# Moving the last two batch-6 input chunks to other buffers and earlier loads, and reordering the kernel's tail on TensorE and VectorE

A Trainium2 kernel in raw Bass, reviewed for correctness before it was run.

## The reference

~~~python
import numpy as np
import jax
import jax.numpy as jnp
def _softmax(x, axis=-1):
    return jax.nn.softmax(x, axis=axis)
def _gelu(x):
    return jax.nn.gelu(x, approximate=True)
def _silu(x):
    return jax.nn.silu(x)
def _sigmoid(x):
    return jax.nn.sigmoid(x)
def _layernorm(x, axis=-1, eps=1e-05):
    m = jnp.mean(x, axis=axis, keepdims=True)
    v = jnp.var(x, axis=axis, keepdims=True)
    return (x - m) / jnp.sqrt(v + eps)
def _scatter_add(tgt, idx, src, axis=0):
    return tgt.at[idx].add(src)
def _segment_sum(src, seg, n):
    return jax.ops.segment_sum(src, seg, n)
kernel_name = 'mk_cond_resid_d2_seqx_r2_b4e9fa'
def setup_inputs(seed: int=0):
    np.random.seed(seed)
    _w = jnp.asarray
    def _rec_inputs():
        import jax
        import jax.numpy as jnp
        _rk = jax.random.key(seed)
        x = -0.0002928 + 1 * jax.random.normal(jax.random.fold_in(_rk, 1), (8, 512, 512), jnp.float32)
        _lenS = 512 - jax.random.randint(jax.random.fold_in(_rk, 7), (8,), 0, max(1, 512 // 4) + 1, jnp.int32)
        _lenS2 = 512 - jax.random.randint(jax.random.fold_in(_rk, 8), (8,), 0, max(1, 512 // 4) + 1, jnp.int32)
        cond_256 = -0.106481 + 1.03144 * jax.random.normal(jax.random.fold_in(_rk, 12), (8, 128), jnp.float32)
        _validS = jnp.arange(512)[None, :] < _lenS[:, None]
        _validS2 = jnp.arange(512)[None, :] < _lenS2[:, None]
        _causal = jnp.tril(jnp.ones((512, 512), dtype=bool))
        mask_SxS_bk1 = jnp.broadcast_to(_validS[0:1, :], (512, 512))
        return (x, cond_256, mask_SxS_bk1)
    x, cond_256, mask_SxS_bk1 = _rec_inputs()
    def _L0_cond_setup():
        import jax, jax.numpy as jnp
        import numpy as np
        EPS = 1e-06
        key = jax.random.key(seed)
        ks = jax.random.split(key, 8)
        B, S, E, C = (2, 1024, 512, 128)
        x = jax.random.normal(ks[0], (B, S, E), dtype=jnp.float32)
        mask = jnp.triu(jnp.ones((S, S), dtype=bool), k=1)
        conditioning = jax.random.normal(ks[1], (B, C), dtype=jnp.float32)
        sc = 1.0 / np.sqrt(E)
        Wq = jax.random.normal(ks[2], (E, E), dtype=jnp.float32) * sc
        Wk = jax.random.normal(ks[3], (E, E), dtype=jnp.float32) * sc
        Wv = jax.random.normal(ks[4], (E, E), dtype=jnp.float32) * sc
        Wo = jax.random.normal(ks[5], (E, E), dtype=jnp.float32) * sc
        rms_scale = jnp.ones((E,), dtype=jnp.float32)
        Wc = jax.random.normal(ks[6], (2 * E, C), dtype=jnp.float32) * 0.02
        bc = jax.random.normal(ks[7], (2 * E,), dtype=jnp.float32) * 0.02
        return {'x': x, 'mask': mask, 'conditioning': conditioning, 'Wq': Wq, 'Wk': Wk, 'Wv': Wv, 'Wo': Wo, 'rms_scale': rms_scale, 'Wc': Wc, 'bc': bc}
    _L0_cond_all = _L0_cond_setup()
    _L0_cond_in = {k: v for k, v in _L0_cond_all.items() if k in ('Wq', 'Wk', 'Wv', 'Wo', 'rms_scale', 'Wc', 'bc')}
    del _L0_cond_all
    def _L1_cond_setup():
        import jax, jax.numpy as jnp
        import numpy as np
        EPS = 1e-08
        def hamilton(q1, q2):
            w1, x1, y1, z1 = (q1[..., i, :] for i in range(4))
            w2, x2, y2, z2 = (q2[..., i, :] for i in range(4))
            w = w1 * w2 - x1 * x2 - y1 * y2 - z1 * z2
            x = w1 * x2 + x1 * w2 + y1 * z2 - z1 * y2
            y = w1 * y2 - x1 * z2 + y1 * w2 + z1 * x2
            z = w1 * z2 + x1 * y2 - y1 * x2 + z1 * w2
            return jnp.stack([w, x, y, z], axis=-2)
        def _normalize(q):
            return q / jnp.sqrt(jnp.sum(q * q, axis=0, keepdims=True) + EPS)
        key = jax.random.key(seed)
        k1, k2, k3, k4 = jax.random.split(key, 4)
        B, T, d_model = (4, 2048, 512)
        quat_dim = d_model // 4
        x = jax.random.normal(k1, (B, T, d_model), dtype=jnp.float32)
        q_left = jax.random.normal(k2, (4, quat_dim), dtype=jnp.float32)
        q_right = jax.random.normal(k3, (4, quat_dim), dtype=jnp.float32)
        spectral_gate = jax.random.uniform(k4, (1, 1, 1, quat_dim), dtype=jnp.float32)
        return {'x': x, 'q_left': q_left, 'q_right': q_right, 'spectral_gate': spectral_gate}
    _L1_cond_all = _L1_cond_setup()
    _L1_cond_in = {k: v for k, v in _L1_cond_all.items() if k in ('q_right', 'spectral_gate')}
    del _L1_cond_all
    return {'x': x, 'cond_256': cond_256, 'mask_SxS_bk1': mask_SxS_bk1, 'L0_cond_Wq': _L0_cond_in['Wq'], 'L0_cond_Wk': _L0_cond_in['Wk'], 'L0_cond_Wv': _L0_cond_in['Wv'], 'L0_cond_Wo': _L0_cond_in['Wo'], 'L0_cond_rms_scale': _L0_cond_in['rms_scale'], 'L0_cond_Wc': _L0_cond_in['Wc'], 'L0_cond_bc': _L0_cond_in['bc'], 'L1_cond_q_right': _L1_cond_in['q_right'], 'L1_cond_spectral_gate': _L1_cond_in['spectral_gate']}
def reference(x, cond_256, mask_SxS_bk1, L0_cond_Wq, L0_cond_Wk, L0_cond_Wv, L0_cond_Wo, L0_cond_rms_scale, L0_cond_Wc, L0_cond_bc, L1_cond_q_right, L1_cond_spectral_gate):
    import jax
    import jax.numpy as jnp
    def _L0_cond_ref(x, mask, conditioning, Wq, Wk, Wv, Wo, rms_scale, Wc, bc):
        import jax, jax.numpy as jnp
        import numpy as np
        EPS = 1e-06
        B, S, E = x.shape
        H = 16
        D = E // H
        scale = D ** (-0.5)
        def proj(W):
            return (x @ W.T).reshape(B, S, H, D).transpose(0, 2, 1, 3)
        q, k, v = (proj(Wq), proj(Wk), proj(Wv))
        scores = jnp.einsum('bhsd,bhtd->bhst', q, k) * scale
        scores = jnp.where(mask[None, None, :, :], -jnp.inf, scores)
        attn = jax.nn.softmax(scores, axis=-1)
        out = jnp.einsum('bhst,bhtd->bhsd', attn, v)
        out = out.transpose(0, 2, 1, 3).reshape(B, S, E)
        out = out @ Wo.T
        rms = jnp.sqrt(jnp.mean(out * out, axis=-1, keepdims=True) + EPS)
        xn = out / rms * rms_scale
        mod = jax.nn.silu(conditioning) @ Wc.T + bc
        shift, sc = jnp.split(mod, 2, axis=-1)
        xn = xn * (1.0 + sc[:, None, :]) + shift[:, None, :]
        return xn
    def _L1_cond_ref(x, q_left, q_right, spectral_gate):
        import jax, jax.numpy as jnp
        import numpy as np
        EPS = 1e-08
        def hamilton(q1, q2):
            w1, x1, y1, z1 = (q1[..., i, :] for i in range(4))
            w2, x2, y2, z2 = (q2[..., i, :] for i in range(4))
            w = w1 * w2 - x1 * x2 - y1 * y2 - z1 * z2
            x = w1 * x2 + x1 * w2 + y1 * z2 - z1 * y2
            y = w1 * y2 - x1 * z2 + y1 * w2 + z1 * x2
            z = w1 * z2 + x1 * y2 - y1 * x2 + z1 * w2
            return jnp.stack([w, x, y, z], axis=-2)
        def _normalize(q):
            return q / jnp.sqrt(jnp.sum(q * q, axis=0, keepdims=True) + EPS)
        B, T, d_model = x.shape
        quat_dim = d_model // 4
        x_quat = x.reshape(B, T, 4, quat_dim)
        x_spectral = jnp.fft.fft(x_quat, axis=1)
        x_filtered = jnp.fft.ifft(x_spectral * spectral_gate, axis=1).real.astype(x.dtype)
        q_left_n = _normalize(q_left)
        q_right_n = _normalize(q_right)
        conj_sign = jnp.array([1.0, -1.0, -1.0, -1.0], dtype=x.dtype)[:, None]
        q_right_conj = q_right_n * conj_sign
        x_right = hamilton(x_filtered, q_right_conj)
        x_rotated = hamilton(q_left_n, x_right)
        return x_rotated.reshape(B, T, d_model)
    x = x + _L0_cond_ref(x, mask_SxS_bk1, cond_256, L0_cond_Wq, L0_cond_Wk, L0_cond_Wv, L0_cond_Wo, L0_cond_rms_scale, L0_cond_Wc, L0_cond_bc)
    x = x + _L1_cond_ref(x, cond_256, L1_cond_q_right, L1_cond_spectral_gate)
    return x
_drawn_inputs = setup_inputs
def setup_inputs(seed=0):
    import zlib
    import numpy as np
    out = dict(_drawn_inputs(seed))
    spreads = {'L0_cond_rms_scale': (1.0, 0.2)}
    factors = {'L0_cond_bc': 2.863}
    for name, (base, spread) in spreads.items():
        noise = np.random.default_rng([zlib.crc32(name.encode()), seed]).standard_normal(out[name].shape)
        drawn = base * np.exp(spread * noise) if base else spread * noise
        out[name] = jnp.asarray(drawn.astype(out[name].dtype))
    for name, factor in factors.items():
        out[name] = (out[name] * factor).astype(out[name].dtype)
    return out
~~~

## The kernel before

This version passed the check below.

Parts that the change does not touch are left out, as marked.

~~~python
from contextlib import ExitStack
import concourse.bass as bass
from concourse import mybir
ALU = mybir.AluOpType
ACT = mybir.ActivationFunctionType
AX_X = mybir.AxisListType.X
F32 = mybir.dt.float32
F32R = mybir.dt.float32r
BF16 = mybir.dt.bfloat16
U8 = mybir.dt.uint8
P = 128
B, S, E = 8, 512, 512
H, D = 16, 32
C = 128
KC = E // P
TC = S // P
HG = P // D
NG = H // HG
U = B * NG
TILES = TC * HG
N = U * TILES
RING, SLOTS = 12, HG + 1
EARLY = ((4, range(0, 3)), (5, range(3, 6)), (6, range(6, 9)))
EARLY_END = 9
SCORE_AHEAD, MASK_AHEAD, EXP_AHEAD = 7, 5, 2
SCORE_BANKS, TURN_BANKS = 3, 3
ALL, HALVES = tuple(range(TC)), ((0, 1), (2, 3))
GROUPS = [(u, ALL) for u in range(U - 2)] + [(u, half) for half in HALVES for u in (U - 2, U - 1)]
V = len(GROUPS)
ORDER = [(v, u, i, c) for v, (u, chunks) in enumerate(GROUPS) for i in range(HG) for c in chunks]
SIZE = [HG * len(chunks) for _, chunks in GROUPS]
FIRST = [sum(SIZE[:v]) for v in range(V + 1)]
KIND = ["early"] * NG + ["whole"] * (U - 2 - NG) + ["half"] * 4
GROUP_OF = {(u, c): v for v, (u, chunks) in enumerate(GROUPS) for c in chunks}
VALUES_AT = {"early": 1, "whole": 1, "half": 1}
INVERT_AT = {'early': 0, 'whole': 0, 'half': 0}
SPREAD_AT = {"half": 1}
SCALE_OUT_AT = {'early': 1, 'whole': 1, 'half': 2}
NORM_AT = {'early': 3, 'whole': 3, 'half': 4}
HI_AT = {"half": 6}
LO_AT = {'half': 6}
MASKS = {'early': (2, 1, 1, 0, 0, 3, 1, 1, 1, 0, 2, 1, 1, 1, 1, 0), 'whole': (2, 1, 1, 0, 0, 3, 1, 1, 1, 0, 2, 1, 1, 1, 1, 0), 'half': (0, 1, 2, 2, 1, 1, 1, 0)}
EXPS = {'early': (0, 5, 2, 0, 0, 0, 2, 0, 2, 1, 0, 0, 3, 1, 0, 0), 'whole': (0, 5, 2, 0, 0, 0, 2, 0, 2, 1, 0, 0, 3, 1, 0, 0), 'half': (0, 2, 1, 1, 1, 2, 0, 1)}
BY_ACT = {'early': '0101010101010101', 'whole': '0101010101010101', 'half': '01010011'}
BY_ACT = "".join(BY_ACT[kind] for kind in KIND)
HELD_AT = {c: [(c, at) for at in (3, 4, 4, 6, 6, 8, 9, 10, 10, 12, 13, 14)] for c in range(TC)}
HELD_OUT = {(c + 1, 1): c for c in range(TC)}
CHUNKS, LATE = TC * B - 3, (TC * B - 3, TC * B - 2, TC * B - 1)
POOL_GROUPS, LATE_X = V - 5, TC * (B - 1)
PROJECT_AT = {m: [(m + NG, at) for at in (3, 4, 4, 6, 6, 8, 9, 10, 10, 12, 13, 14)] for m in range(CHUNKS - 3)}
# ... lines 51 to 54 left out
LATE_SHIFTS = {V - 4: (V - 4 - NG,), V - 3: (V - 3 - NG, LATE_X), V - 2: (LATE_X + 1, LATE_X + 2), V - 1: (LATE_X + 3,)}
SQUARE = {(m + NG + 1, 0): m for m in range(CHUNKS - 1)} | {(V - 1, 2): CHUNKS - 1}
RESCALE = {(m + NG + 1, 1): m for m in range(CHUNKS - 1)} | {(V - 1, 2): CHUNKS - 1}
RESIDUAL = {(m + NG + 1, 1 if m < CHUNKS - 3 else 3): m for m in range(CHUNKS - 1)} | {(V - 1, 6): CHUNKS - 1}
WARM = 10
MASKED = 1e30
QSCALE = -float(D) ** -0.5
RMS_EPS, NORM_EPS = 1e-6, 1e-8
def f32(ap):
    return ap.bitcast(F32)
class Rows:
    def __init__(self, nc, ctx, scr):
        self.q = ctx.enter_context(nc.sbuf_tensor("q_rows", [P, 2, HG, S], F32R))
        self.k = ctx.enter_context(nc.sbuf_tensor("k_rows", [P, 2, HG, S], F32R))
        self.q_in = [ctx.enter_context(nc.semaphore(f"q_in{i}")) for i in range(2)]
        self.k_in = [ctx.enter_context(nc.semaphore(f"k_in{i}")) for i in range(2)]
        self.last_k_in = ctx.enter_context(nc.semaphore("last_k_in"))
# ... lines 72 to 81 left out
class Scores:
    def __init__(self, nc, ctx, rows, mask_bias, probs, score_ps):
        self.rows, self.mask_bias, self.probs, self.ps = rows, mask_bias, probs, score_ps
        self.den = ctx.enter_context(nc.sbuf_tensor("den", [P, 2, HG, TC], F32))
        self.least = ctx.enter_context(nc.sbuf_tensor("least", [P, 32], F32))
        self.scored, self.masked, self.exped, self.turned, self.inverted, self.spread, self.passed = [
            ctx.enter_context(nc.semaphore(n))
# ... lines 89 to 117 left out
class Kept:
    def __init__(self, nc, ctx):
        def sb(name, shape, dt):
            return ctx.enter_context(nc.sbuf_tensor(name, shape, dt))
# ... lines 122 to 125 left out
        self.v_in = [ctx.enter_context(nc.semaphore(f"v_in{i}")) for i in range(2)]
# ... lines 127 to 129 left out
def projections(nc, held, block, banks, xT, wT, scr, raw, setup, rows, scores, late, kept, done, wo_hi, wo_lo, mask,
                condT, cond, wcT, bc, rms_scale, q_right, gate, mod_scr, mask_bias, rot, ident):
    with ExitStack() as ctx:
        def sb(name, shape, dt):
            return ctx.enter_context(nc.sbuf_tensor(name, shape, dt))
        def sem(name):
            return held.enter_context(nc.semaphore(name))
# ... lines 137 to 173 left out
        w_in = [sem(f"w_in{i}") for i in range(2)]
        x_in = [sem(f"x_in{i}") for i in range(2)]
        first_w_in = [sem(f"first_w_in{k}") for k in range(KC)]
        first_x_in = [sem(f"first_x_in{k}") for k in range(KC)]
# ... lines 178 to 186 left out
        VT, QKT = TC, 2 * NG
        TASKS = VT + QKT
        W_ORDER = (2, 0, 1, 3)
        LOADED = 16 * 8
        @block.sync
        def _(sp):
            def load_x(b, p):
                sp.dma_start(x_raw[p], xT[b].rearrange("(k p) t -> p k t", p=P)).then_inc(x_in[p], 16)
            def load_w(n):
                sp.dma_start(w_raw[n % 2], wT[W_ORDER[n]].rearrange("(k p) e -> p k e", p=P)).then_inc(w_in[n % 2], 16)
# ... lines 197 to 211 left out
            sp.dma_start(rms8[:, :], rms_scale.partition_broadcast(B)).then_inc(loaded, 16)
            load_x(1, 1)
            sp.wait_ge(second_lo, KC)
            load_w(3)
# ... lines 216 to 223 left out
            def batch(b, p, more, unit=None):
                for c in range(TC) if unit != 1 else ():
                    store_v(b, c)
                if more:
                    if not (isinstance(b, int) and b == 0):
                        sp.wait_ge(x_lo_ready, b)
                    load_x(b + 2, p)
                for which in range(2):
                    if unit == 0 and which == 1:
# ... lines 233 to 261 left out
        def _(act):
# ... lines 263 to 265 left out
            def split_x(b, p):
                act.wait_ge(x_in[p], 8 * (b + p))
                if not (isinstance(b, int) and b < 2):
                    act.wait_ge(projected, TASKS * (b - 1))
                act.activation(x_hi[:, p], x_raw[p], ACT.Copy).then_inc(x_hi_ready, 1)
            def batch(b, p, more, first=False, last=False):
                tiles_of_v = 0 if last else VT
                for c in range(tiles_of_v):
                    act.wait_ge(projected, TASKS * b + c + 1)
# ... lines 275 to 279 left out
                for m in range(QKT):
# ... lines 281 to 283 left out
                    act.activation(qk_hi[m % 4], proj[:, m % 4, :], ACT.Copy,
                                   scale=QSCALE if m < NG else 1.0).then_inc(qk_hi_ready, 1)
                    if first and m == NG - 1:
                        act.wait_ge(loaded, LOADED)
                        act.activation(c_sig[:, :], cT[:, :], ACT.Exp, scale=-1.0).then_inc(sig_exp, 1)
                    if m == (NG if first else 1) and more:
                        split_x(b + 1, 1 - p)
                    for after, tiles in EARLY:
                        for n in tiles if last and m == after + 1 else ():
                            scores.exp(act, n)
            act.dma_start(x_raw[0][:, 0], xT[0, 0:P, :]).then_inc(first_x_in[0], 16)
# ... lines 295 to 308 left out
        def _(dve):
# ... lines 310 to 334 left out
            def batch(b, p, more, first=False, last=False):
                for m in range(QKT):
                    dve.wait_ge(qk_hi_ready, QKT * b + m + 1)
                    dve.scalar_tensor_tensor(qk_lo[m % 4], proj[:, m % 4, :], QSCALE if m < NG else 1.0,
                                             late[:, m % 4, :], ALU.mult, ALU.subtract).then_inc(qk_lo_ready, 1)
                    if first and m == NG - 1:
                        mask_and_gate()
                    if m == (NG if first else 1) and more:
                        split_x(b + 1, 1 - p)
                    if last and m == 0:
                        dve.wait_ge(rot_ready, 1)
                    for after, tiles in EARLY:
                        for n in tiles if last and m == after else ():
                            scores.mask(dve, n)
            dve.memset(mask_bias[:, 0, :], 1.0).then_inc(warm_set, 1)
# ... lines 350 to 372 left out
        def _(pe):
# ... lines 374 to 378 left out
            def first_values():
                for k in range(KC):
                    for way, hi_count, lo_count in ((0, 2, 0), (1, 2, 1), (2, 2, 2)) if k < KC - 1 else ():
                        pe.wait_ge(first_hi, 2 * k + hi_count)
                        if lo_count:
                            pe.wait_ge(first_lo, 2 * k + lo_count)
                        for c in range(VT):
                            x_part, w_part = x_lo if way == 2 else x_hi, w_lo if way == 1 else w_hi
                            pe.matmul(proj[:, c, :], x_part[:, 0, k, c * P:(c + 1) * P], w_part[2][:, k, :],
                                      start=(k == 0 and way == 0), stop=False)
# ... lines 389 to 403 left out
            def batch(b, p, first=False, last=False):
                if first:
                    first_values()
                if not first:
                    pe.wait_ge(x_lo_ready, b)
                for c in range(VT) if not (first or last) else ():
                    pe.wait_ge(qk_lo_ready, QKT * b - 4 + c + 1)
                    t = slice(c * P, (c + 1) * P)
                    passes(proj[:, c, :], lambda k: x_hi[:, p, k, t], lambda k: x_lo[:, p, k, t],
                           lambda k: w_hi[2][:, k, :], lambda k: w_lo[2][:, k, :])
                for m in range(QKT):
                    if m < 4 and last:
                        pe.wait_ge(qk_lo_ready, QKT * b - 4 + m + 1)
                    elif m < 4:
                        pe.wait_ge(v_copied, VT * b + m + 1)
                    else:
                        pe.wait_ge(qk_lo_ready, QKT * b + m - 3)
                    w = m // NG
# ... lines 422 to 426 left out
                    for after, tiles in EARLY:
                        for n in tiles if last and m == after else ():
                            if n == 0:
                                pe.wait_ge(mod_ready, 1)
# ... lines 431 to 444 left out
        def _(pool):
# ... lines 446 to 487 left out
            for k in range(4):
                to = rot if k == 0 else term
                for j in range(4):
                    last = pool.tensor_tensor(to[:, j], left[:, k], right[:, k, j, :].unsqueeze(1).to_broadcast([P, 4, C]),
# ... lines 492 to 498 left out
def attention(nc, held, block, banks, x, scr, rows, scores, late, late_x, kept, done, mod_scr, out, rot, ident, wo_hi,
              wo_lo):
    with ExitStack() as ctx:
        def sb(name, shape, dt=F32):
            return ctx.enter_context(nc.sbuf_tensor(name, shape, dt))
        def sem(name):
            return held.enter_context(nc.semaphore(name))
# ... lines 506 to 514 left out
        inv_T = sb("inv_T", [P, S])
        o_T = sb("o_T", [P, S])
        o_hi, o_lo, mod = kept.o_hi, kept.o_lo, kept.mod
        x_s = late[:, 4:6, :]
        scaled = sb("scaled", [P, E])
        junk = sb("junk", [P, E], BF16)
# ... lines 521 to 532 left out
        mod_in = [sem(f"mod_in{i}") for i in range(2)]
        x_in = [sem(f"xc_in{i}") for i in range(2)]
        stored = [sem(f"stored{i}") for i in range(2)]
        out_act, out_dve = sem("out_act"), sem("out_dve")
        scale_turned, scale_out = sem("scale_turned"), sem("scale_out")
        valued, normed = sem("valued"), sem("normed")
        o_hi_ready, o_ready = sem("o_hi_ready"), sem("o_ready")
        y_ready = sem("y_ready")
        squared = sem("squared")
# ... lines 542 to 547 left out
        paired = sem("paired")
        rotated = sem("rotated")
        PLACES = []
        for n, (v, u, i, c) in enumerate(ORDER):
# ... lines 552 to 555 left out
        PLACE = {what: at for at, what in enumerate(PLACES)}
        def by_act(n):
            return BY_ACT[n] == "1"
        def outs(eng, n):
            return BY_ACT[:n + 1].count("1" if eng == "act" else "0")
        def turn_bank(what, n):
            return turn_ps[PLACE[what, n] % TURN_BANKS]
        def bank_free(pe, what, n):
            at = PLACE[what, n] - TURN_BANKS
            kind, n = PLACES[at] if at >= 0 else (None, 0)
            if kind == "scale":
                pe.wait_ge(scale_out, n + 1)
            elif kind == "tile" and by_act(n):
                pe.wait_ge(out_act, outs("act", n))
            elif kind == "tile":
                pe.wait_ge(out_dve, outs("dve", n))
        def span(chunks):
            return slice(chunks[0] * P, (chunks[-1] + 1) * P)
        def take_waits(eng):
            eng.sem_inc(passed, 1)
        def rotation_products(eng, to, chunk):
            return eng.tensor_tensor(to.rearrange("p j (i d) -> p j i d", i=4), rot[:, :, :, :],
                                     chunk.rearrange("p (j d) -> p j d", j=4).unsqueeze(2).to_broadcast([P, 4, 4, C]),
                                     ALU.mult)
        rows.last_k = values_and_k[:, 0]
        late_mix = [probs[:, 4 * j:4 * j + 4, :] for j in range(3)]
        late_out = [turned_probs[:, 3, j, :] for j in range(3)]
        late_in = [sem(f"late_in{c}") for c in range(TC)]
        late_stored = [sem(f"late_stored{j}") for j in range(3)]
        late_squared, late_scaled, late_rstd_ready = sem("late_squared"), sem("late_scaled"), sem("late_rstd_ready")
        late_mean, late_summed, late_mixed = sem("late_mean"), sem("late_summed"), sem("late_mixed")
        late_paired, late_added, late_rotated = sem("late_paired"), sem("late_added"), sem("late_rotated")
        def x_of(m):
            return late_x[:, m % TC] if m >= LATE_X else x_s[:, m % 2]
        def y_of(m):
            return y_ps if m < CHUNKS else late_ps[:, m - CHUNKS, :]
        @block.sync
        def _(sp):
            def load_unit(u):
                if u >= 2:
                    sp.wait_ge(scored, TILES * (u - 1))
                for r in range(4):
                    rows.load_q(sp, u, r)
                    if u < U - 1:
                        rows.load_k(sp, u, r)
            def load_v(b):
                if b >= 2:
                    sp.wait_ge(valued, NG * (b - 1))
                if b == B - 1:
                    sp.wait_ge(held_stored, 16 * TC)
                sp.dma_start(v_sb[:, b % 2], scr["v"][b].rearrange("c p e -> p c e")).then_inc(v_in[b % 2], 16)
            def load_mod(b):
                if b >= 2:
                    sp.wait_ge(summed, TC * (b - 1))
                sp.dma_start(mod[:, b % 2], mod_scr[b].partition_broadcast(P)).then_inc(mod_in[b % 2], 16)
            def load_x(b, c):
                if TC * b + c >= 2:
                    sp.wait_ge(rotated, TC * b + c - 1)
                sp.dma_start(x_s[:, c % 2], x[b, c * P:(c + 1) * P, :]).then_inc(x_in[c % 2], 16)
            def store(m):
                b, c = m // TC, m % TC
                sp.wait_ge(rotated, m + 1)
                sp.dma_start(out[b, c * P:(c + 1) * P, :], acc[:, c % 2]).then_inc(stored[c % 2], 16)
            def store_held(c):
                sp.wait_ge(held_copied, c + 1)
                sp.dma_start(scr["v"][B - 1, c], scaled[:, :]).then_inc(held_stored, 16)
            for j in range(4):
                sp.wait_ge(qk_stored[j], 16 * 4 * B)
            sp.wait_ge(mod_stored, 16)
            for v, (u, chunks) in enumerate(GROUPS):
                b, g = u // NG, u % NG
                if v == NG:
                    sp.wait_ge(held_made, TC)
                    load_v(1)
                    load_mod(0)
                if 1 <= v <= NG:
                    store_held(v - 1)
                if NG <= v < NG + LATE_X:
                    load_x(v // NG - 1, v % NG)
                if v >= NG + 2:
                    store(v - NG - 2)
                if u + 2 < U:
                    load_unit(u + 2)
                if v == V - 6:
                    sp.wait_ge(valued, NG * (B - 1))
                    for r in range(4):
                        rows.load_k(sp, U - 1, r)
                if g == 0 and b > 0:
                    load_mod(b)
                if g == 1 and 0 < b < B - 1:
                    load_v(b + 1)
                if v == V - 5:
                    for c in range(TC):
                        sp.dma_start(late_x[:, c], x[B - 1, c * P:(c + 1) * P, :]).then_inc(late_in[c], 16)
            store(CHUNKS - 1)
            for j, m in enumerate(LATE):
                sp.wait_ge(late_rotated, j + 1)
                sp.dma_start(out[m // TC, m % TC * P:(m % TC + 1) * P, :], late_out[j]).then_inc(late_stored[j], 16)
            for j in range(2):
                sp.wait_ge(stored[j], 16 * len(range(j, CHUNKS, 2)))
            for j in range(3):
                sp.wait_ge(late_stored[j], 16)
        @block.tensor
        def _(pe):
            def turn(n):
                pe.wait_ge(exped, n + 1)
                if n < 2:
# ... lines 663 to 668 left out
            def turn_scale(v):
# ... lines 670 to 674 left out
                last.then_inc(scale_turned, 1)
            def values(v, part):
                u, chunks = GROUPS[v]
                b, g, cols = u // NG, u % NG, span(chunks)
                if part == 0 and v % NG == 0:
                    pe.wait_ge(v_in[b % 2], 16 * (b // 2 + 1))
                if part == 0:
                    if v == 0:
                        pe.wait_ge(qk_lo_ready, 2 * NG * B)
                    pe.wait_ge(out_act, outs("act", FIRST[v + 1] - 1))
                    pe.wait_ge(out_dve, outs("dve", FIRST[v + 1] - 1))
                    if v > 0:
                        pe.wait_ge(normed if v <= POOL_GROUPS else o_ready, v)
                for i in range(HG):
                    h = HG * g + i
                    last = pe.matmul(value_ps[i * D:(i + 1) * D, cols], v_sb[:, b % 2, part, h * D:(h + 1) * D],
                                     turned_probs[:, (HG * u + i) % SLOTS, part, cols],
                                     start=(part == 0), stop=(part == TC - 1))
                if part == TC - 1:
                    last.then_inc(valued, 1)
            def held_values(c, part):
                k, way = part // 3, part % 3
                if part == 0 and c == 0:
                    pe.wait_ge(qk_lo_ready, 2 * NG * B)
                if part == 0 and c > 0:
                    pe.wait_ge(held_copied, c)
                left = kept.x_lo if way == 2 else kept.x_hi
                right = kept.w_lo_v if way == 1 else kept.w_hi_v
                last = pe.matmul(y_ps, left[:, (B - 1) % 2, k, c * P:(c + 1) * P], right[:, k, :],
                                 start=(part == 0), stop=(part == 11))
                if part == 11:
                    last.then_inc(held_made, 1)
            def project(m, part):
                b, c = m // TC, m % TC
                k, way = part // 3, part % 3
                if way == 0:
                    pe.wait_ge(o_ready, GROUP_OF[NG * b + k, c] + 1)
                if part == 0 and m == 0:
                    pe.wait_ge(held_copied, TC)
                if part == 0 and 0 < m < CHUNKS:
                    pe.wait_ge(scaled_ready, m)
                if part == 0 and m >= CHUNKS:
                    pe.wait_ge(masked, N)
                t = slice(c * P, (c + 1) * P)
                left = o_lo if way == 2 else o_hi
                right = wo_lo if way == 1 else wo_hi
                last = pe.matmul(y_of(m), left[:, b % 2, k, t], right[:, k, :], start=(part == 0), stop=(part == 11))
                if part == 11:
                    last.then_inc(y_ready, 1)
            for n, (v, u, i, c) in enumerate(ORDER):
                t = n - FIRST[v]
                if t == VALUES_AT[KIND[v]] and v > 0:
                    for part in range(TC):
                        values(v - 1, part)
                    turn_scale(v - 1)
                if EARLY_END <= n + SCORE_AHEAD < N:
                    scores.score(pe, n + SCORE_AHEAD)
                for held_c, places in HELD_AT.items():
                    for part, place in enumerate(places):
                        if place == (v, t):
                            held_values(held_c, part)
                for m, places in PROJECT_AT.items():
                    for part, (group, at) in enumerate(places):
                        if FIRST[group] + at == n:
                            project(m, part)
                turn(n)
            for part in range(TC):
                values(V - 1, part)
            turn_scale(V - 1)
            for parts in (range(9), range(9, 12)):
                for m in LATE[1:]:
                    for part in parts:
                        project(m, part)
            for j in range(2):
                pe.wait_ge(late_mixed, j + 1)
                for k in range(4):
                    last = pe.matmul(turn_ps[j], ident[:, :], late_mix[j][:, k, :],
                                     start=(k == 0), stop=(k == 3))
                last.then_inc(late_added, 1)
        @block.vector
        def _(dve):
            def invert(v):
                dve.wait_ge(exped, FIRST[v + 1])
                chunks = slice(GROUPS[v][1][0], GROUPS[v][1][-1] + 1)
                if v > 0:
                    dve.wait_ge(spread, v)
                dve.reciprocal(inv[:, :, chunks], den[:, v % 2, :, chunks]).then_inc(inverted, 1)
            def move_out(n):
                v, u, i, c = ORDER[n]
                h = HG * u + i
                dve.wait_ge(turned, n + 1)
                if h >= SLOTS:
                    dve.wait_ge(valued, GROUP_OF[(h - SLOTS) // HG, c] + 1)
                dve.tensor_copy(turned_probs[:, h % SLOTS, :, c * P:(c + 1) * P],
                                turn_bank("tile", n).rearrange("p (j t) -> p j t", j=TC)).then_inc(out_dve, 1)
            def norm(v):
                cols = span(GROUPS[v][1])
                dve.wait_ge(valued, v + 1)
                dve.wait_ge(scale_out, v + 1)
                if v > 0:
                    dve.wait_ge(o_ready, v)
                to = o_T if v < POOL_GROUPS else value_ps
                dve.tensor_tensor(to[:, cols], value_ps[:, cols], inv_T[:, cols], ALU.mult).then_inc(normed, 1)
            def split_lo(v):
# ... lines 779 to 781 left out
                dve.tensor_tensor(o_lo[:, b % 2, g, cols], value_ps[:, cols], f32(o_hi[:, b % 2, g, cols]),
                                  ALU.subtract).then_inc(o_ready, 1)
            def held_out(c):
                dve.wait_ge(held_made, c + 1)
# ... lines 786 to 798 left out
            def residual(m):
# ... lines 800 to 802 left out
                dve.wait_ge(shifted, m + 1)
                dve.scalar_tensor_tensor(x_of(m), scaled[:, :], rstd[:, c % 2:c % 2 + 1], x_of(m),
                                         ALU.mult, ALU.add).then_inc(summed, 1)
            def late_rescale(j):
                y = y_of(LATE[j])
                dve.wait_ge(late_squared, j + 1)
                dve.tensor_tensor(y, y, mod[:, 1, E:], ALU.mult).then_inc(late_scaled, 1)
            def late_residual(j):
                y = y_of(LATE[j])
                dve.wait_ge(late_scaled, j + 1)
                dve.wait_ge(late_rstd_ready, j + 1)
                dve.wait_ge(shifted, LATE[j] + 1)
                dve.scalar_tensor_tensor(y, y, late_rstd[:, j:j + 1], x_of(LATE[j]), ALU.mult, ALU.add).then_inc(
                    late_summed, 1)
            def late_products(j):
                dve.wait_ge(turned, N)
                dve.wait_ge(late_summed, j + 1)
                rotation_products(dve, late_mix[j], y_of(LATE[j])).then_inc(late_mixed, 1)
            for c in range(TC):
                dve.wait_ge(v_stored[c], 16 * (B - 1))
            dve.wait_ge(mod_stored, 16)
            masks = MASK_AHEAD
            for n, (v, u, i, c) in enumerate(ORDER):
                t = n - FIRST[v]
                if t == INVERT_AT[KIND[v]] and v > 0:
                    invert(v - 1)
                for _ in range(MASKS[KIND[v]][t]):
                    if EARLY_END <= masks < N:
                        scores.mask(dve, masks)
                    masks += 1
                if (v, t) in HELD_OUT:
                    held_out(HELD_OUT[v, t])
                if (v, t) in RESCALE:
                    rescale(RESCALE[v, t])
                if (v, t) in RESIDUAL:
                    residual(RESIDUAL[v, t])
                if t == NORM_AT[KIND[v]] and v > 0:
                    norm(v - 1)
                if v > POOL_GROUPS and t == LO_AT[KIND[v]]:
                    split_lo(v - 1)
                if not by_act(n - 1) and n > 0:
                    move_out(n - 1)
            invert(V - 1)
            late_rescale(0)
            norm(V - 1)
            split_lo(V - 1)
            late_residual(0)
            late_products(0)
            for j in (1, 2):
                late_rescale(j)
                late_residual(j)
                late_products(j)
            mix = late_mix[2]
            dve.wait_ge(late_mixed, 3)
            dve.tensor_tensor(mix[:, 0:2, :], mix[:, 0:2, :], mix[:, 2:4, :], ALU.add).then_inc(late_paired, 1)
            dve.wait_ge(late_paired, 1)
            dve.wait_ge(valued, V)
            dve.wait_ge(late_rotated, 2)
            dve.tensor_tensor(late_out[2], mix[:, 0, :], mix[:, 1, :], ALU.add).then_inc(late_rotated, 1)
        @block.scalar
        def _(act):
            def move_out(n):
                v, u, i, c = ORDER[n]
                h = HG * u + i
                act.wait_ge(turned, n + 1)
                if h >= SLOTS:
                    act.wait_ge(valued, GROUP_OF[(h - SLOTS) // HG, c] + 1)
                act.activation(turned_probs[:, h % SLOTS, :, c * P:(c + 1) * P],
                               turn_bank("tile", n).rearrange("p (j t) -> p j t", j=TC),
                               ACT.Copy).then_inc(out_act, 1)
            def spread_inverse(v):
                chunks = slice(GROUPS[v][1][0], GROUPS[v][1][-1] + 1)
                act.wait_ge(inverted, v + 1)
                act.wait_ge(scale_turned, v)
# ... lines 877 to 898 left out
            def late_square(j):
                act.wait_ge(y_ready, LATE[j] + 1)
                act.wait_ge(squared, CHUNKS)
                if j > 0:
                    act.wait_ge(late_squared, j)
                act.activation(junk[:, :], y_of(LATE[j]), ACT.Square,
                               accum_out=late_sum_sq[:, j:j + 1]).then_inc(late_squared, 1)
            for c in range(TC):
# ... lines 907 to 909 left out
            for n, (v, u, i, c) in enumerate(ORDER):
# ... lines 911 to 915 left out
                if (v, t) in SQUARE:
                    square(SQUARE[v, t])
                if v > POOL_GROUPS and t == SPREAD_AT[KIND[v]]:
                    spread_inverse(v - 1)
                if t == SCALE_OUT_AT[KIND[v]] and v > 0:
                    move_scale(v - 1)
                if v > POOL_GROUPS and t == HI_AT[KIND[v]]:
                    split_hi(v - 1)
                if by_act(n - 1) and n > 0:
# ... lines 925 to 937 left out
        def _(pool):
# ... lines 939 to 944 left out
            def split(u):
# ... lines 946 to 949 left out
                take_waits(pool)
                pool.tensor_copy(o_hi[:, b % 2, g, :], o_T[:, :]).then_inc(o_hi_ready, 1)
                pool.wait_ge(o_hi_ready, u + 1)
                pool.tensor_tensor(o_lo[:, b % 2, g, :], o_T[:, :], f32(o_hi[:, b % 2, g, :]),
                                   ALU.subtract).then_inc(o_ready, 1)
            def shift(m):
                b, c = m // TC, m % TC
                if c == 0:
                    pool.wait_ge(mod_in[b % 2], 16 * (b // 2 + 1))
                if m >= LATE_X:
                    pool.wait_ge(late_in[c], 16)
                else:
                    pool.wait_ge(x_in[c % 2], 16 * (m // 2 + 1))
                pool.tensor_tensor(x_of(m), x_of(m), mod[:, b % 2, 0:E], ALU.add).then_inc(shifted, 1)
            def rms(m):
                c = m % TC
# ... lines 966 to 980 left out
            def rotate(m):
# ... lines 982 to 985 left out
                if m >= 1:
                    pool.wait_ge(rotated, m)
                rotation_products(pool, mix, x_of(m)).then_inc(mixing, 1)
                if m == CHUNKS - 1:
                    late_rms(0)
                pool.wait_ge(mixing, m + 1)
                pool.tensor_tensor(mix[:, 0:2, :], mix[:, 0:2, :], mix[:, 2:4, :], ALU.add).then_inc(paired, 1)
                pool.wait_ge(paired, m + 1)
                pool.tensor_tensor(acc[:, c % 2], mix[:, 0, :], mix[:, 1, :], ALU.add).then_inc(rotated, 1)
            pool.wait_ge(turned, 1)
            pool.memset(neg_half[:, :], -0.5).then_inc(half_set, 1)
            pool.wait_ge(half_set, 1)
            for v in range(V):
                if 0 < v <= POOL_GROUPS:
                    spread_inverse(v - 1)
                if v > NG:
                    rms(v - NG - 1)
                if 0 < v <= POOL_GROUPS:
                    split(v - 1)
                if v <= POOL_GROUPS:
                    if v > NG:
                        rotate(v - NG - 1)
                    if v >= NG:
                        shift(v - NG)
                else:
                    for m in LATE_SHIFTS[v]:
                        shift(m)
# ... lines 1013 to 1015 left out
def program(nc, x, xT, cond, condT, mask, wT, rms_scale, wcT, bc, q_right, gate, out):
    scr = {n: nc.dram_tensor(f"{n}_scratch", (B * NG, 2, P, S), F32, kind="Internal").ap() for n in "qk"}
    scr["v"] = nc.dram_tensor("v_scratch", (B, TC, P, E), F32, kind="Internal").ap()
    mod_scr = nc.dram_tensor("mod_scratch", (B, 2 * E), F32, kind="Internal").ap()
    with ExitStack() as ctx:
        wo_hi = ctx.enter_context(nc.sbuf_tensor("wo_hi", [P, KC, E], F32R))
        wo_lo = ctx.enter_context(nc.sbuf_tensor("wo_lo", [P, KC, E], F32R))
        mask_bias = ctx.enter_context(nc.sbuf_tensor("mask_bias", [P, TC, S], BF16))
        rot = ctx.enter_context(nc.sbuf_tensor("rot", [P, 4, 4, C], F32))
        ident = ctx.enter_context(nc.sbuf_tensor("ident", [P, P], F32))
        with nc.sbuf_tensor("raw", [P, 4, KC, S], F32) as raw:
            pass
        with nc.sbuf_tensor("over_q_and_k", [P, 3, KC, S], F32), nc.sbuf_tensor("late_x", [P, TC, E], F32) as late_x:
            pass
        rows = Rows(nc, ctx, scr)
        late = ctx.enter_context(nc.sbuf_tensor("late", [P, 8, 512], F32))
        with nc.sbuf_tensor("setup", [P, RING * S], F32) as setup:
            pass
        probs = ctx.enter_context(nc.sbuf_tensor("probs", [P, RING, S], F32))
        banks = ctx.enter_context(nc.psum_tensor("banks", [P, 8, 512], F32))
        kept = Kept(nc, ctx)
        scores = Scores(nc, ctx, rows, mask_bias, probs, banks[:, 8 - SCORE_BANKS:8, :])
        projected, qk_lo_ready, mod_stored = [ctx.enter_context(nc.semaphore(n))
                                              for n in ("projected", "qk_lo_ready", "mod_stored")]
        v_stored = [ctx.enter_context(nc.semaphore(f"v_stored{i}")) for i in range(4)]
        qk_stored = [ctx.enter_context(nc.semaphore(f"qk_stored{i}")) for i in range(4)]
        done = projected, qk_lo_ready, v_stored, qk_stored, mod_stored
        block = ctx.enter_context(nc.Block())
        projections(nc, ctx, block, banks, xT, wT, scr, raw, setup, rows, scores, late, kept, done, wo_hi, wo_lo, mask,
                    condT, cond, wcT, bc, rms_scale, q_right, gate, mod_scr, mask_bias, rot, ident)
        attention(nc, ctx, block, banks, x, scr, rows, scores, late, late_x, kept, done, mod_scr, out, rot, ident, wo_hi,
                  wo_lo)
def kernel(**inputs):
# ... lines 1049 to 1051 left out
    def laid(a):
        return np.ascontiguousarray(a)
    nc = bacc.Bacc("TRN2", target_bir_lowering=False, num_devices=1)
    x, cond = np.asarray(inputs["x"]), np.asarray(inputs["cond_256"])
# ... lines 1056 to 1071 left out
    dram = {n: nc.dram_tensor(f"in_{n}", a.shape, mybir.dt.from_np(a.dtype), kind="ExternalInput").ap()
            for n, a in arrays.items()}
    out = nc.dram_tensor("out_0", (B, S, E), F32, kind="ExternalOutput").ap()
# ... lines 1075 to 1077 left out
    r = run_bass_kernel_spmd(nc, [{f"in_{n}": a for n, a in arrays.items()}], core_ids=[0])
    return r.results[0]["out_0"]
~~~

## The change

The change fetches the last two streamed input chunks, 26 and 27, earlier in the closing phase. Chunk 26 goes into `o_T`, which is idle once GpSimd has split its last group, and chunk 27 takes the `x_s` slot that chunk 24 leaves, so neither load waits for the usual two-slot rotation. In the tail, TensorE finishes output chunk 30 completely before starting chunk 31. VectorE performs the first late residual before the last group's normalisation.

~~~diff
--- before.py
+++ after.py
@@ -585,9 +585,11 @@
         late_squared, late_scaled, late_rstd_ready = sem("late_squared"), sem("late_scaled"), sem("late_rstd_ready")
         late_mean, late_summed, late_mixed = sem("late_mean"), sem("late_summed"), sem("late_mixed")
         late_paired, late_added, late_rotated = sem("late_paired"), sem("late_added"), sem("late_rotated")
         def x_of(m):
-            return late_x[:, m % TC] if m >= LATE_X else x_s[:, m % 2]
+            if m >= LATE_X:
+                return late_x[:, m % TC]
+            return {LATE_X - 2: o_T[:, :], LATE_X - 1: x_s[:, 0]}.get(m, x_s[:, m % 2])
         def y_of(m):
             return y_ps if m < CHUNKS else late_ps[:, m - CHUNKS, :]
         @block.sync
         def _(sp):
@@ -608,11 +610,16 @@
                 if b >= 2:
                     sp.wait_ge(summed, TC * (b - 1))
                 sp.dma_start(mod[:, b % 2], mod_scr[b].partition_broadcast(P)).then_inc(mod_in[b % 2], 16)
             def load_x(b, c):
-                if TC * b + c >= 2:
-                    sp.wait_ge(rotated, TC * b + c - 1)
-                sp.dma_start(x_s[:, c % 2], x[b, c * P:(c + 1) * P, :]).then_inc(x_in[c % 2], 16)
+                m = TC * b + c
+                if m == LATE_X - 2:
+                    sp.wait_ge(o_ready, POOL_GROUPS)
+                elif m == LATE_X - 1:
+                    sp.wait_ge(rotated, LATE_X - 3)
+                elif m >= 2:
+                    sp.wait_ge(rotated, m - 1)
+                sp.dma_start(x_of(m), x[b, c * P:(c + 1) * P, :]).then_inc(x_in[c % 2], 16)
             def store(m):
                 b, c = m // TC, m % TC
                 sp.wait_ge(rotated, m + 1)
                 sp.dma_start(out[b, c * P:(c + 1) * P, :], acc[:, c % 2]).then_inc(stored[c % 2], 16)
@@ -629,10 +636,14 @@
                     load_v(1)
                     load_mod(0)
                 if 1 <= v <= NG:
                     store_held(v - 1)
-                if NG <= v < NG + LATE_X:
+                if NG <= v < NG + LATE_X - 2:
                     load_x(v // NG - 1, v % NG)
+                if v == U - 3:
+                    load_x(B - 2, TC - 2)
+                if v == U - 2:
+                    load_x(B - 2, TC - 1)
                 if v >= NG + 2:
                     store(v - NG - 2)
                 if u + 2 < U:
                     load_unit(u + 2)
@@ -740,12 +751,11 @@
                 turn(n)
             for part in range(TC):
                 values(V - 1, part)
             turn_scale(V - 1)
-            for parts in (range(9), range(9, 12)):
-                for m in LATE[1:]:
-                    for part in parts:
-                        project(m, part)
+            for m in LATE[1:]:
+                for part in range(12):
+                    project(m, part)
             for j in range(2):
                 pe.wait_ge(late_mixed, j + 1)
                 for k in range(4):
                     last = pe.matmul(turn_ps[j], ident[:, :], late_mix[j][:, k, :],
@@ -843,11 +853,11 @@
                 if not by_act(n - 1) and n > 0:
                     move_out(n - 1)
             invert(V - 1)
             late_rescale(0)
+            late_residual(0)
             norm(V - 1)
             split_lo(V - 1)
-            late_residual(0)
             late_products(0)
             for j in (1, 2):
                 late_rescale(j)
                 late_residual(j)
~~~

## The check

The check is the build for the chip, then a run in the instruction-level simulator with its race detector on. The run must end, and the outputs must be finite and agree with the reference within bounds. The ways it can end:

A. it passes
B. a data race: two accesses to the same memory (SBUF, PSUM or DRAM) that nothing orders, a PSUM bank conflict among them
C. a semaphore race: a wait that different increments can meet, or an increment or clear that is not ordered with a wait and can change what the wait sees
D. deadlock or hang: instructions wait on each other for ever, whether the build finds the cycle, the simulator stops, or the run times out
E. NaN or inf turns up in an output or on the way
F. wrong values: finite, but they differ from the reference by more than the check allows
G. a read of memory that was never written or still holds another tile's data, or an access out of bounds
H. the build refuses the kernel: no space, an operand or instruction that the hardware rules do not allow, or a check of the builder such as low-precision accumulation
I. the chip stops the program with an error

## The review, before the run

Constants: V=34, U=32, POOL_GROUPS=29, LATE_X=28, CHUNKS=29, LATE=(29,30,31). The special cases in `x_of` are m=26 (`o_T`) and m=27 (`x_s[:, 0]`).

**`o_T` reuse: safe.** `norm(v)` writes it only for v < 29, and `split(0..28)` on GpSimd reads it. The load waits `o_ready >= 29`, which the last `o_lo` subtraction of `split(28)` raises. VectorE's first `o_ready` increment comes after `norm(29)`, which waits `o_ready >= 29`, so no other increment can meet this wait. Later norms write `value_ps`. The shape is [128, 512] F32 in both uses.

**`x_s[:, 0]` data: safe.** Its last user is chunk 24. `rotated >= LATE_X - 3` is 25, reached when `rotate(24)` ends. Chunk 25 keeps `x_s[:, 1]`.

**Load counts: safe.** The main condition now covers v=4..29, so m=0..25. Chunk 26 is issued at v=29 and chunk 27 at v=30. Each `x_in` semaphore still gets 14 loads, 224 in all.

**`x_in[0]`, chunk 24 then 26: safe.** `shift(24)` waits `x_in[0] >= 208` in GpSimd's v=28 trip. `split(28)` follows it in program order, so `o_ready >= 29` implies that the wait has passed before load 26 is issued.

**`x_in[1]`, chunk 25 then 27: doubtful.** GpSimd's v=29 trip runs `rms(24)`, `split(28)`, `rotate(24)`, then `shift(25)`. `shift(25)` waits `x_in[1] >= 16 * (25 // 2 + 1)`, which is 208. Twelve earlier loads give 192, and load 25 must supply the other 16.

Load 27 also increments `x_in[1]`, and it now waits only for `rotated >= 25`. `rotate(24)` raises that before `shift(25)` has waited. The old rule, `rotated >= m - 1`, gave 26, so it required `rotate(25)`, which follows `shift(25)`.

The other sync-engine waits between the two loads do not close the gap:
- `o_ready >= 29` and `rotated >= 24` both precede `shift(25)`.
- `scored >= 480` in `load_unit(31)` is met by TensorE at tile n=472, in group 29. The first consumer of `shift(25)` is `residual(25)`, on VectorE at (30, 1).

Nothing else waits for load 25 to land. Loads 25 and 27 can therefore be in flight together on one semaphore, and eight increments from each would reach 208 with chunk 25 incomplete. The Trainium skill's page "DMA: Bandwidth & Descriptors" states that completion is not FIFO per issuing engine and calls for one semaphore per in-flight slot. In practice load 25 probably lands long before, so the numbers would be right. The order is still missing, and a race detector looks for exactly that. The rest of the kernel splits such cases (`late_in[c]`, `last_k_in`, `late_stored[j]`).

**Sync-engine stall at v=29: safe.** `o_ready >= 29` now precedes `store(23)` and `load_unit(31)`. `split(28)` needs neither. TensorE first needs unit 31 at score 488, issued at n=481.

**`late_residual(0)` before `norm(V - 1)`: no cycle found.** `late_rescale(0)` already preceded that norm and waited `late_squared >= 1`, so ScalarE's first late square cannot depend on it. `late_rms(0)` sits inside `rotate(28)`, fed by `residual(28)` at (33, 6), before the tail. The omitted GpSimd tail lines leave a little doubt.

**TensorE tail order: safe.** Chunks 30 and 31 accumulate in separate `late_ps` banks. Each `start=(part == 0)` clears only its own bank, and `y_ready` still counts 31 then 32. Part 9 of chunk 30 waits `o_ready >= 34`, which `split_lo(V - 1)` raises without needing chunk 31.

**Numerics and initialisation:** the arithmetic is unchanged, and `shift(26)` and `shift(27)` wait for 224 before they read.

The place that deserves least trust is `sp.wait_ge(rotated, LATE_X - 3)` paired with the shared `x_in[c % 2]`.

A 0.18, B 0.06, C 0.69, D 0.04, E 0.005, F 0.01, G 0.005, H 0.01, I 0.00

Forecast: C

## The result

The version failed with a semaphore race.

~~~text
SemaphoreRace: SP (I-2172) increments semaphore 168:xc_in1 from 208 to 224 and is not ordered after Pool (I-13774)'s wait for it >= 208, which can be met by SP (I-2157) (incremented it to 208) and also by this update: on hardware the wait may pass after either.
~~~

## The repair

A later version passed the same check. Against the failing version:

~~~diff
--- before.py
+++ after.py
@@ -610,18 +610,19 @@
                 if b >= 2:
                     sp.wait_ge(summed, TC * (b - 1))
                 sp.dma_start(mod[:, b % 2], mod_scr[b].partition_broadcast(P)).then_inc(mod_in[b % 2], 16)
             def load_x(b, c):
                 m = TC * b + c
                 if m == LATE_X - 2:
                     sp.wait_ge(o_ready, POOL_GROUPS)
                 elif m == LATE_X - 1:
                     sp.wait_ge(rotated, LATE_X - 3)
+                    sp.wait_ge(shifted, LATE_X - 2)
                 elif m >= 2:
                     sp.wait_ge(rotated, m - 1)
                 sp.dma_start(x_of(m), x[b, c * P:(c + 1) * P, :]).then_inc(x_in[c % 2], 16)
             def store(m):
                 b, c = m // TC, m % TC
                 sp.wait_ge(rotated, m + 1)
                 sp.dma_start(out[b, c * P:(c + 1) * P, :], acc[:, c % 2]).then_inc(stored[c % 2], 16)
             def store_held(c):
                 sp.wait_ge(held_copied, c + 1)
@@ -848,21 +849,21 @@
                     residual(RESIDUAL[v, t])
                 if t == NORM_AT[KIND[v]] and v > 0:
                     norm(v - 1)
                 if v > POOL_GROUPS and t == LO_AT[KIND[v]]:
                     split_lo(v - 1)
                 if not by_act(n - 1) and n > 0:
                     move_out(n - 1)
             invert(V - 1)
             late_rescale(0)
-            late_residual(0)
             norm(V - 1)
             split_lo(V - 1)
+            late_residual(0)
             late_products(0)
             for j in (1, 2):
                 late_rescale(j)
                 late_residual(j)
                 late_products(j)
             mix = late_mix[2]
             dve.wait_ge(late_mixed, 3)
             dve.tensor_tensor(mix[:, 0:2, :], mix[:, 0:2, :], mix[:, 2:4, :], ALU.add).then_inc(late_paired, 1)
             dve.wait_ge(late_paired, 1)
~~~

## Which parts matter

Each of these was run through the same check:

- only the part of the repair at lines 619 to 619 (from `elif m >= 2:`) of the failing version: passed the check
- only the part of the repair at lines 857 to 860 (from `late_residual(0)`) of the failing version: failed with a semaphore race, as before

## Why

The fault is in the new `load_x` branch `elif m == LATE_X - 1: sp.wait_ge(rotated, LATE_X - 3)`. It lets chunk 27's load be issued before `shift(25)` has passed its wait on the semaphore that both chunks share.

`load_x` still signals `x_in[c % 2]`, so every odd chunk up to 27 counts on `xc_in1`. Chunks 1, 3, ..., 23 are twelve loads and give 192. Chunk 25 is the thirteenth and brings 208; chunk 27 is the fourteenth and brings 224. In `shift(m)` the wait is `16 * (m // 2 + 1)`, which is 208 on this semaphore only for m=25. So the message names chunk 27's load as I-2172, chunk 25's as I-2157, and `shift(25)`'s wait as Pool's I-13774.

On GpSimd, the v=29 trip runs `rms(24)`, `split(28)`, `rotate(24)` and then `shift(25)`. `rotate(24)` raises `rotated` to 25, which is exactly the new condition. GpSimd has not yet reached the wait for 208 at that point.

On the sync engine, chunk 25 is loaded in trip v=29 and chunk 27 in trip v=30. In the printed code these waits stand between them:
- `o_ready >= 29`, raised by `split(28)`, which comes before `shift(25)`.
- `rotated >= 24`, in `store(23)`.
- `scored >= 480`, in `load_unit(31)`. TensorE scores tile 479 at n=472, while the first consumer of `shift(25)` is `residual(25)` at (30, 1), from n=481.

None of them follows `shift(25)`, and none waits for load 25 to land. Load 27's increment can therefore arrive before the wait for 208 is met, and the wait can be met by either update.

Before the change, chunk 27 waited for `rotated >= m - 1`, which is 26. `rotate(25)` raises that in GpSimd's v=30 trip, after `shift(25)` in program order. That line was a guard on the slot, and it also ordered the semaphore. When chunk 27 moved to `x_s[:, 0]`, the slot needed only `rotate(24)`, and the weaker wait dropped the semaphore order.

The repair adds `sp.wait_ge(shifted, LATE_X - 2)`, a wait for 26. The calls to `shift` run in the order of m and each adds 1, so 26 means that `shift(25)` has finished. It can finish only after its wait for 208, so load 27 is issued after that wait. Load 25 has also landed by then, because nothing else could supply its last 16 counts. This cures the race. The failing version's `rotated` wait remains and guards the data in `x_s[:, 0]`. No cycle arises: load 25 is issued earlier on the sync engine, and `shift(25)` needs nothing from load 27.

The runs of parts decide the rest. The added wait alone passed. Moving `late_residual(0)` back below `split_lo(V - 1)` alone failed as before, so VectorE's tail order had nothing to do with this failure. The TensorE tail order and the reuse of `o_T` stay in the passing version.

A separate semaphore for chunk 27 should also remove the race; not run. The evidence does not show whether the two loads ever overlap in time, nor why `late_residual(0)` was moved back.

## On a chip

It could do harm: the Trainium skill's page "DMA: Bandwidth & Descriptors" says that two DMAs in flight on one semaphore can meet a wait early, and reports stale reads from that on trn2. Here, if eight engines had finished both loads while the other eight had finished neither, the count would reach 208, and `shift(25)` would add to a chunk only partly loaded, with the late data landing on top of its result. That the ordering permits this rests on the code; how often the two loads would overlap is not shown.

## The review in hindsight

The review was right, and its deciding step was to treat each `x_in` semaphore apart from the buffers. It counted 192 before load 25, named `shift(25)`'s wait for 208, and placed `rotate(24)` before `shift(25)` within GpSimd's v=29 trip, so that `rotated >= 25` says nothing about that wait. It compared this with the old condition, 26, and then ruled out the other sync-engine waits with numbers. It also cleared the same question for chunks 24 and 26, and the part runs agree: adding the wait for chunk 27 alone was enough.

Its doubt about moving `late_residual(0)` was mild: it found no cycle and left a little doubt over the omitted lines. The passing run with that line still moved supports its finding.

## What to carry to other kernels

When a load moves to another buffer or is issued earlier, check two orders separately: that the buffer is free, and, where the wait of the previous load's consumer on the same semaphore does not count the new load, that this wait has been passed or the previous load has landed. A wait written for the slot may have been supplying the second order as well, and weakening it to fit the new slot can drop that second order. For the second order, one can wait on a signal that the consumer raises after its own wait, as the passing version does, wait for the previous load to land before the new one is issued, or follow the Trainium skill's rule of one semaphore per in-flight slot; none of these replaces the check that the buffer is free.
